# A change to a kernel

A Trainium2 kernel in raw Bass for eight cores. Each change is traced through the code before it is run; then its result is given, and at the end why.

## The inputs

From the reference program:

~~~python
kernel_name = 'mk_recurrent_d1_jaxref_1024_9c03bb'
def setup_inputs(seed: int = 0):
    np.random.seed(seed)
    _w = jnp.asarray
    def _L0_attn_setup():
        import jax, jax.numpy as jnp
        import numpy as np
        EMBED_DIM = 1024
        NUM_HEADS = 16
        HEAD_DIM = EMBED_DIM // NUM_HEADS
        BATCH = 2
        SEQ = 2048
        key = jax.random.key(seed)
        ks = jax.random.split(key, 9)
        f16 = jnp.float16
        def w(k):
            return (jax.random.normal(k, (EMBED_DIM, EMBED_DIM), dtype=jnp.float32) * 0.02).astype(f16)
        def b(k):
            return (jax.random.normal(k, (EMBED_DIM,), dtype=jnp.float32) * 0.02).astype(f16)
        hidden = (jax.random.normal(ks[0], (BATCH, SEQ, EMBED_DIM), dtype=jnp.float32) * 0.5).astype(f16)
        return {'hidden_states': hidden, 'wq': w(ks[1]), 'bq': b(ks[2]), 'wk': w(ks[3]), 'bk': b(ks[4]), 'wv': w(ks[5]), 'bv': b(ks[6]), 'wo': w(ks[7]), 'bo': b(ks[8])}
    _L0_attn_in = _L0_attn_setup()
    def _L0_ffn_setup():
        import jax, jax.numpy as jnp
        import numpy as np
        R = 64
        key = jax.random.key(seed)
        k1, k2, k3 = jax.random.split(key, 3)
        B, S, D_IN, D_OUT = (8, 4096, 1024, 1024)
        x = jax.random.normal(k1, (B, S, D_IN), dtype=jnp.float32)
        weight = jax.random.normal(k2, (D_OUT, D_IN), dtype=jnp.float32) * (1.0 / np.sqrt(D_IN))
        disha = jax.random.normal(k3, (R, D_OUT), dtype=jnp.float32) * 0.01
        return {'x': x, 'weight': weight, 'disha': disha}
    _L0_ffn_in = _L0_ffn_setup()
    _d = {
        "L0_attn_hidden_states": _L0_attn_in["hidden_states"],
        "L0_attn_wq": _L0_attn_in["wq"],
        "L0_attn_bq": _L0_attn_in["bq"],
        "L0_attn_wk": _L0_attn_in["wk"],
        "L0_attn_bk": _L0_attn_in["bk"],
        "L0_attn_wv": _L0_attn_in["wv"],
        "L0_attn_bv": _L0_attn_in["bv"],
        "L0_attn_wo": _L0_attn_in["wo"],
        "L0_attn_bo": _L0_attn_in["bo"],
        "L0_ffn_weight": _L0_ffn_in["weight"],
        "L0_ffn_disha": _L0_ffn_in["disha"],
    }
    _x0 = _d["L0_attn_hidden_states"]
    _d["L0_attn_hidden_states"] = jax.random.normal(jax.random.fold_in(jax.random.key(seed), 1), (8, 2048, 1024), dtype=_x0.dtype)
    del _x0
    return _d
~~~

## The kernel

This version passes the check below. Parts that the changes do not touch are left out, as marked.

~~~python
import numpy as np
import concourse.bass as bass
import concourse.mybir as mybir
from concourse.bass_utils import run_bass_kernel_spmd
from contextlib import ExitStack
F32 = mybir.dt.float32
F16 = mybir.dt.float16
AF = mybir.ActivationFunctionType
ALU = mybir.AluOpType
T, E, H, D = 2048, 1024, 16, 64
NP = 128
NTT = T // NP
ECH = E // NP
NTC = 4
NPAIR = H // 2
QW = 32
NPT = 4
LOG_SET = "natural_log_exp_and_others"
EXP_SET = "exp_and_others"
def batches():
    out, u = [], 0
    for tc in range(NTC):
        for p in range(NPAIR):
            for sc in range(0, 4 * tc + 4, 2):
                out.append((tc, p, [(u + i, sc + i, max(0, sc + i - 4 * tc) * NP) for i in range(2)]))
                u += 2
    return out
BS = batches()
UNITS = [(u, tc, p, sc, off) for tc, p, units in BS for u, sc, off in units]
FIRST = {}
LAST = {}
for _b, (_tc, _p, _units) in enumerate(BS):
    FIRST.setdefault((_tc, _p), _b)
    LAST[_tc, _p] = _b
def kq(tc, *pairs):
    return [(k, tc, p) for p in pairs for k in "KQ"]
GSPLIT = 18
def mix(a, b):
    keyed = [((i + 0.5) / len(a), 0, x) for i, x in enumerate(a)] + [((i + 0.5) / len(b), 1, x) for i, x in enumerate(b)]
    return [x for _, _, x in sorted(keyed, key=lambda y: y[:2])]
def tile_order():
    v = {(c, h): [("V", t, h) for t in range(4 * c, 4 * c + 4)] for c in range(NTC) for h in range(2)}
    g = [("G", t, h) for t in range(NTT) for h in range(2)]
    o = [("O", t, h) for t in range(NTT) for h in range(2)]
    out = v[0, 0] + kq(0, 0)
    out += kq(0, 1, 2) + v[0, 1] + kq(0, 3, 4, 5, 6, 7) + v[1, 0] + kq(1, 0, 1)
    out += kq(1, 2) + mix(kq(1, 3) + v[1, 1] + kq(1, 4, 5, 6, 7), g[0:8]) + v[2, 0] + kq(2, 0, 1)
    out += mix(kq(2, 2, 3) + v[2, 1] + kq(2, 4, 5, 6, 7), g[8:10]) + mix(g[10:GSPLIT] + v[3, 0], []) + kq(3, 0, 1)
    out += mix(kq(3, 2, 3) + v[3, 1] + kq(3, 4), g[GSPLIT:]) + kq(3, 5, 6, 7) + o
    return out
PACE = {0: 15.0, 1: 8.5, 2: 7.0, 3: 5.0}
EARLY = [("V", 2, 0), ("V", 3, 0)]
WINDOW = 4
def chunks(t):
    return ECH + (t[0] == "O" and t[1] >= 12)
class Plan:
    def __init__(self):
        self.tiles = tile_order()
        self.order = {e: [] for e in ("PE", "ACT", "DVE", "POOL", "SP")}
        self.free = dict.fromkeys(self.order, 0.0)
        self.done = {}
        self.waiting = {e: [] for e in self.order}
        self.dma_free = self.locked = 0.0
        self.bank = {}
        self.before = {}
        self.number = {}
        self.held = [None] * 8
        self.open = []
        self.next_s = self.next_pv = 0
        self.left = list(range(len(self.tiles)))
        self.chunks = 0
        self.quota, due = [], 0.0
        for tc, p, _ in BS:
# ... lines 74 to 77 left out
    def job(self, engine, token, us, rank, *after):
        self.waiting[engine].append([rank, len(self.waiting[engine]), token, us, list(after)])
    def side_work(self):
        job = self.job
        sizes = {"X": 0.25, "XR": 0.25, "XT": 0.5, "WV": 0.5, "WQK": 0.5, "WL": 0.25, "WO": 2.0, "D2": 0.25,
                 "CST": 0.15, "BV": 0.3, "BO": 0.25, "STO": 0.25}
        self.sizes = sizes
# ... lines 85 to 87 left out
        for tt in range(4, NTT):
# ... lines 89 to 94 left out
        for tt in range(4, NTT):
# ... lines 96 to 98 left out
        for tt in range(NTT):
            if tt >= 12:
                after = kq(3, *range(NPAIR)) + [(k, t, h) for k in "VG" for t in range(12, 16) for h in range(2)]
            elif tt >= 4:
                after = [("ADD", 2 * tt - 8), ("ADD", 2 * tt - 7)]
            else:
                after = [("LNA", 12 + tt)]
            job("SP", ("XR", tt), 0.45, 20, *after)
        for m in range(2 * NTT):
            job("SP", ("STO", m), 0.45, 10, ("ADD", m))
        for tt in range(NTT):
            late = [("Q", tt // 4 - 1, 2 + tt % 4)] if tt >= 8 else []
            job("DVE", ("SA", tt), 0.7, 0.5 if tt < 4 else 20 + tt, ("X", tt), *([("LNA", tt - 2)] if tt >= 2 else []), *late)
            job("DVE", ("STAT", tt), 0.95, 0.5 if tt < 4 else 20 + tt, ("SA", tt))
            if tt < 4:
                job("ACT", ("LNR", tt), 0.65, 0, ("STAT", tt))
            else:
                job("POOL", ("RSTD", tt), 1.0, 0.5, ("STAT", tt))
            job("DVE", ("LNA", tt), 0.6, 0 if tt < 4 else 19 + tt, ("LNR" if tt < 4 else "RSTD", tt),
                *([("T", tt - 2, 1) if tt - 2 < 4 else ("XT", tt - 2)] if tt >= 2 else []))
            if tt < 4:
                job("ACT", ("EVT", tt, 0), 0.62, 0, ("T", tt, 0))
                job("DVE", ("EVT", tt, 1), 0.62, 0, ("T", tt, 1))
        job("ACT", ("SET",), 1.3, 1, ("EVT", 3, 0), ("LNR", 3))
        job("DVE", ("BQ",), 0.2, 0.6, ("CST",), ("LNA", 1))
        job("DVE", ("D2H",), 0.7, 21, ("D2",))
        for i in range(2 * ECH):
            job("DVE", ("WEFF", i), 0.75, 22, ("WL", i), ("D2H",))
        for b, (tc, p, units) in enumerate(BS):
            for u, sc, off in units:
                job("ACT", ("E", u), 0.2 + 2 * (512 - off) * 0.835e-3, 2 + u * 1e-4, ("S", u),
                    *([("PV", b - NPT)] if b >= NPT else [("SET",)]))
                if sc >= 4 * tc:
                    job("POOL", ("MASK", u), 0.72, u * 1e-4, ("E", u))
        for k in range(32):
            tc, p = k // 8, k % 8
            rank = -1 + k * 1e-3
            job("DVE", ("N1", k), 0.7, rank, ("PV", LAST[tc, p]))
            job("DVE", ("N2", k), 0.85, rank, ("N1", k))
            job("DVE", ("N3", k), 0.68, rank, ("N2", k))
            job("DVE", ("N4", k), 0.72, rank, ("N3", k))
        g_before = []
        for n, t in enumerate(self.tiles):
            kind, i, j = t
            if kind in "KQV":
                if kind in "KQ" and i == 0:
                    job("ACT", ("EV",) + t, 0.66, 1 + n * 1e-3, t, ("BQ",))
                else:
                    job("DVE", ("EV",) + t, 0.75, n * 1e-3, t, *([("BV",)] if kind == "V" else []))
            elif kind == "G":
                job("ACT", ("TH", i, j), 0.64, 1 + n * 1e-3, t, *g_before[-2:-1])
                job("DVE", ("GM", i, j), 0.72, n * 1e-3, ("TH", i, j))
                g_before.append(("GM", i, j))
            else:
                m = 2 * i + j
                if m < 24:
                    job("DVE", ("OM", m), 0.72, n * 1e-3, t, ("BO",), *([("STO", m - 4)] if m >= 4 else [("EV", "Q", 3, 7)]))
                    job("DVE", ("OG", m), 0.72, n * 1e-3, ("OM", m), ("GM", i, j))
                    job("DVE", ("ADD", m), 0.72, n * 1e-3, ("OG", m), ("XR", i))
                else:
                    job("DVE", ("OM", m), 0.72, n * 1e-3, t, ("GM", i, j), ("EV", "Q", 3, 7))
                    job("DVE", ("ADD", m), 0.72, n * 1e-3, ("OM", m), ("XR", i))
    def ready(self, after):
        t = 0.0
        for a in after:
            if a not in self.done:
                return None
            t = max(t, self.done[a])
        return t
    def pick(self, engine):
        best, first = None, None
        known = []
        for at, w in enumerate(self.waiting[engine]):
            t = self.ready(w[4])
            if t is not None:
                t = max(t + 0.08, self.free[engine])
                known.append((t, w[0], w[1], at))
                first = t if first is None else min(first, t)
        for t, rank, nth, at in known:
            if t <= first + 0.02 and (best is None or (rank, nth) < best[:2]):
                best = (rank, nth, at)
        return (first, best[2]) if best else None
    def tile_needs(self, t, ec):
        kind, i, j = t
        half = ec // 4
        if kind == "V":
            return [("EVT", i, half) if i < 4 else ("XT", i), ("WV", j, half)]
        if kind in "KQ":
            return [("EVT", x, half) if x < 4 else ("XT", x) for x in range(4 * i, 4 * i + 4)] + [("WQK", 8 * i + j)]
        if kind == "G":
            return [("EVT", i, half) if i < 4 else ("XT", i), ("WEFF", 2 * ECH - 1)]
        e = ec - (i >= 12)
        return [("WO",), ("N4", 8 * (i // 4) + e)] if e >= 0 else [("BO",)]
    def pe_choices(self):
        out = []
        now = self.free["PE"]
        def add(rank, what, on, after, slack):
            t = self.ready(after)
            if t is not None:
                out.append((max(now, t + slack), rank, what, on))
        taken = {self.bank[x] for x, _ in self.open}
        n, half = divmod(self.number.get("T", 0), 2)
        if n < 4:
            add(0, "T", (n, half), [("LNA", n), ("CST",)] + ([("EVT", n - 2, half)] if n >= 2 else []), 0.1)
        b = self.next_s
        if b < len(BS):
# ... lines 205 to 207 left out
            if b:
                after += [("E", u) for u, _, _ in BS[b - 1][2]]
                if all(a in self.done for a in after):
                    early = min(0.225, self.done[after[-1]] - self.done[after[-2]])
            add(1 if self.chunks >= self.quota[b] else 4, "S", b, after, 0.1 - early)
        b = self.next_pv
        if b < len(BS):
            tc, p, units = BS[b]
            after = [("MASK" if sc >= 4 * tc else "E", u) for u, sc, _ in units]
            after += [("EV", "V", sc, p // 4) for _, sc, _ in units]
            if b == FIRST[tc, p] and 8 * tc + p:
                after.append(("N4", 8 * tc + p - 1))
            elif b == 0:
                after += [("EV",) + t for t in EARLY]
            add(2, "PV", b, after, 0.2)
        for n, ec in self.open:
            add(3, "MM", n, self.tile_needs(self.tiles[n], ec), 0.1)
        for place, n in enumerate(self.left[:WINDOW]):
            t = self.tiles[n]
# ... lines 227 to 229 left out
            for k in banks:
                if k not in taken:
# ... lines 232 to 234 left out
                    if 2 <= k < 6:
                        after.append(("E", len(UNITS) - 1))
                    if t[0] == "G" and t[1] < 13 and t[1] > 0:
                        c = (t[1] - 1) // 4
                        after += [x for x in kq(c, *range(8))] + [(w, t[1] - 1, h) for w in "VG" for h in range(2)]
                    add(3.5 + place * 0.02 + k * 0.002, "NEW", (n, k), after, 0.1)
        return out
    def pe_run(self, start, what, on):
# ... lines 243 to 248 left out
        elif what == "S":
            o.append(("S", on))
            us = 0.11
            for u, _, off in BS[on][2]:
                us += (512 - off) / 2400
                self.done["S", u] = start + us + 0.15
            self.free["PE"] = start + us + 0.11
# ... lines 256 to 282 left out
    def walk(self):
        while True:
# ... lines 285 to 314 left out
            else:
                self.done[token] = start + us
        assert not any(self.waiting.values()), {e: w[:3] for e, w in self.waiting.items()}
        assert not self.left and self.next_pv == len(BS) and not self.open
def build_program():
    nc = bass.Bass("TRN2", target_bir_lowering=False)
    plan = Plan()
    TILES = plan.tiles
    x_d = nc.dram_tensor("x", [T, E], F16, kind="ExternalInput").ap()
    wqk_d = nc.dram_tensor("wqk", [NPAIR, NP, 2 * ECH * NP], F16, kind="ExternalInput").ap()
    wv_d = nc.dram_tensor("wv", [2, NP, ECH, 512], F16, kind="ExternalInput").ap()
    wo_d = nc.dram_tensor("wo", [NP, ECH, E], F16, kind="ExternalInput").ap()
    wT_d = nc.dram_tensor("wT", [E, E], F32, kind="ExternalInput").ap()
    disha_d = nc.dram_tensor("disha", [64, E], F32, kind="ExternalInput").ap()
    bv_d = nc.dram_tensor("bv", [NP, E], F16, kind="ExternalInput").ap()
    bo_d = nc.dram_tensor("bo", [NP, E], F16, kind="ExternalInput").ap()
    cst_d = nc.dram_tensor("cst", [NP, 2 * NP + 2 * ECH], F16, kind="ExternalInput").ap()
    out_d = nc.dram_tensor("out", [T, E], F32, kind="ExternalOutput").ap()
    base = (nc.sbuf_base + 31) // 32 * 32
    top = nc.sbuf_top
    used = 0
    def at(name, shape, dtype, off=None):
        nonlocal used
        per = int(np.prod(shape[1:])) * mybir.dt.size(dtype)
        if off is None:
            off = used
            used += (per + 31) // 32 * 32
        assert base + off + per <= top, (name, off, per, top - base)
        return nc.alloc_sbuf_tensor_at(name, shape, dtype, offset=base + off)
    KT = at("KT", [NP, ECH, T], F16)
    V = at("V", [NP, NTT, E], F16)
    XG = at("XG", [NP, NTT + 1, ECH, NP], F16)
    o_QA = used
    QA = [at(f"QA{i}", [NP, ECH, 512], F16) for i in range(NTC - 1)]
# ... lines 349 to 356 left out
    PT = at("PT", [NP, NPT, 2, 2, 512], F16)
# ... lines 358 to 362 left out
    R = at("R", [NP, 512], F32)
# ... lines 364 to 382 left out
    D2 = at("D2", [NP, E], F32, o_QA + 2 * 8192 + 4096)
    xb = [at(f"xb{i}", [NP, 512], F32, o_wv + 8192 + 2048 * i) for i in range(4)]
    xb += [at(f"xb{4 + i}", [NP, 512], F32, o_wqk + 2048 * i if i < 6 else o_QA + 2048 * (i - 6)) for i in range(8)]
    def out_buffer(m):
        return xb[m % 4] if m < 24 else xb[4 + m - 24]
    def gate(tt, h):
        if tt < 13:
            return XG[:, tt, 4 * h:4 * h + 4, :].rearrange("p a b -> p (a b)")
        return (xn[0], xn[1], G15)[tt - 13][:, h * 512:(h + 1) * 512]
    def residual(tt):
        return XG[:, tt + 1, :, :].rearrange("p a b -> p (a b)") if tt >= 12 else xin[tt % 4][:]
    def keys(tc, ec):
        return XG[:, 4 * tc + 1:4 * tc + 5, ec, :]
    def nth(engine, kind):
        return {t[1:]: i + 1 for i, t in enumerate(x for x in plan.order[engine] if x[0] == kind)}
    n_ev = {k: {t[2:]: i + 1 for i, t in enumerate(x for x in plan.order["DVE"] if x[0] == "EV" and x[1] == k)} for k in "KQV"}
    n_eva = {t[1:]: i + 1 for i, t in enumerate(x for x in plan.order["ACT"] if x[0] == "EV")}
    n_gm, n_om, n_th = nth("DVE", "GM"), nth("DVE", "OM"), nth("ACT", "TH")
    n_mask, n_og = nth("POOL", "MASK"), nth("DVE", "OG")
    n_st = {t: i + 1 for i, t in enumerate(x for x in plan.order["DVE"] if x[0] in ("SA", "STAT"))}
    n_add = {m: v for (m,), v in nth("DVE", "ADD").items()}
    ends = [x[1] for x in plan.order["PE"] if x[0] == "MM" and x[2] == chunks(TILES[x[1]]) - 1]
    n_tile = {TILES[n]: i + 1 for i, n in enumerate(ends)}
    last_use = max(v for (k, i, j), v in n_tile.items() if k in "KQ" and i == 3 or k in "VG" and i >= 12)
    by_th = [t[1:] for t in plan.order["ACT"] if t[0] == "TH"]
    by_om = [t[1] for t in plan.order["DVE"] if t[0] == "OM"]
    assert [t[1:] for t in plan.order["DVE"] if t[0] == "GM"] == by_th
    assert by_om == list(range(2 * NTT))
    with ExitStack() as ctx:
        e = ctx.enter_context
        PSS = e(nc.psum_tensor("PSS", [NP, 4, 512], F32))
        PSO = e(nc.psum_tensor("PSO", [NP, 512], F32))
        PSR = e(nc.psum_tensor("PSR", [NP, 512], F32))
        PSF = e(nc.psum_tensor("PSF", [NP, 2, 512], F32))
        sem = lambda n: e(nc.semaphore(n))
        s_con, s_bv, s_bo, s_d2 = (sem(n) for n in ("s_con", "s_bv", "s_bo", "s_d2"))
        s_wv = [[sem(f"s_wv{h}{i}") for i in range(2)] for h in range(2)]
        s_wo = sem("s_wo")
        s_wqk = [sem(f"s_wqk{i}") for i in range(3)]
        s_wt = [sem(f"s_wt{i}") for i in range(2)]
        s_x = [sem(f"s_x{i}") for i in range(4)]
        s_xl = [sem(f"s_xl{i}") for i in range(4)]
        s_xt = [sem(f"s_xt{i}") for i in range(4)]
        s_cst, s_d2h, s_weff, s_bqk = sem("s_cst"), sem("s_d2h"), sem("s_weff"), sem("s_bqk")
        s_st, s_mv, s_ln, s_rstd, s_xn = (sem(n) for n in ("s_st", "s_mv", "s_ln", "s_rstd", "s_xn"))
        s_ve, s_rstdp = sem("s_ve"), sem("s_rstdp")
        s_t, s_evt = sem("s_t"), [sem(f"s_evt{i}") for i in range(2)]
        s_tile = sem("s_tile")
        s_ev = {k: sem(f"s_ev{k}") for k in "VKQ"}
        s_th, s_gm, s_om = sem("s_th"), sem("s_gm"), sem("s_om")
        s_s, s_exp, s_mask, s_pv = sem("s_s"), sem("s_exp"), sem("s_mask"), sem("s_pv")
        s_n1, s_n2a, s_n2b, s_n2c, s_n3, s_nrm = (sem(n) for n in ("s_n1", "s_n2a", "s_n2b", "s_n2c", "s_n3", "s_nrm"))
        s_og, s_addv, s_eva = sem("s_og"), sem("s_addv"), sem("s_eva")
        s_out = [sem(f"s_out{i}") for i in range(4)]
        s_outlast = sem("s_outlast")
        block = e(nc.Block())
        def ps(n):
            b = plan.bank[n]
            return PSF[:, b, :] if b < 2 else PSS[:, b - 2, :] if b < 6 else (PSO, PSR)[b - 6][:]
        psT = [PSS.ap().bitcast(F16)[:, i, 0:512] for i in range(4)]
        tri2 = bass.AP(cst.ap().tensor, cst.ap().offset + NP, [list(cst.ap().ap[0]), [0, 2], [1, NP]])
        @block.sync
        def sync_program(sp):
            for t in plan.order["SP"]:
                if t[0] == "X":
                    tt = t[1]
                    if tt >= 4:
                        sp.wait_ge(s_xn, tt - 3)
                    sp.dma_start(out=xin[tt % 4][:], in_=x_d[tt * NP:(tt + 1) * NP, :]).then_inc(s_x[tt % 4], 16)
                elif t[0] == "CST":
                    sp.dma_start(out=cst[:], in_=cst_d).then_inc(s_con, 16)
                elif t[0] == "BV":
                    sp.dma_start(out=bvb[:], in_=bv_d).then_inc(s_bv, 16)
                elif t[0] == "WV":
                    _, h, i = t
                    sp.dma_start(out=wv[:, h, 4 * i:4 * i + 4], in_=wv_d[h][:, 4 * i:4 * i + 4]).then_inc(s_wv[h][i], 16)
                elif t[0] == "WQK":
                    c = t[1]
                    if c >= 3:
                        sp.wait_ge(s_tile, max(n_tile[k, (c - 3) // 8, (c - 3) % 8] for k in "KQ"))
                    sp.dma_start(out=wqk[c % 3][:], in_=wqk_d[c % 8].rearrange(
                        "p (a e o) -> p a e o", a=2, e=ECH)).then_inc(s_wqk[c % 3], 16)
                elif t[0] == "D2":
                    sp.dma_start(out=D2[0:64, :], in_=disha_d).then_inc(s_d2, 16)
                    sp.dma_start(out=D2[64:128, :], in_=disha_d).then_inc(s_d2, 16)
                elif t[0] == "WL":
                    i, ec, h = t[1], t[1] // 2, t[1] % 2
                    if i >= 2:
                        sp.wait_ge(s_weff, i - 1)
                    sp.dma_start(out=wbuf[h][:], in_=wT_d[ec * NP:(ec + 1) * NP, h * 512:(h + 1) * 512]).then_inc(s_wt[h], 16)
                elif t[0] == "XT":
                    tt = t[1]
                    sp.wait_ge(s_xn, tt + 1)
                    sp.dma_start_transpose(out=XG[:, tt + 1, :, :], in_=xn[tt % 2][:]).then_inc(s_xt[tt % 4], 16)
                elif t[0] == "WO":
                    sp.wait_ge(s_tile, max(n_tile["G", NTT - 1, h] for h in range(2)))
                    sp.dma_start(out=wo[:], in_=wo_d).then_inc(s_wo, 16)
                elif t[0] == "BO":
                    sp.wait_ge(s_ev["V"], 2 * NTT)
                    sp.dma_start(out=bob[:], in_=bo_d).then_inc(s_bo, 16)
                elif t[0] == "XR":
                    tt = t[1]
                    if tt >= 12:
                        sp.wait_ge(s_tile, last_use)
                        sp.dma_start(out=residual(tt), in_=x_d[tt * NP:(tt + 1) * NP, :]).then_inc(s_xl[tt - 12], 16)
                        continue
                    if tt < 4:
                        sp.wait_ge(s_xn, 12 + tt + 1)
                    else:
                        sp.wait_ge(s_addv, max(n_add[2 * (tt - 4) + h] for h in range(2)))
                    sp.dma_start(out=xin[tt % 4][:], in_=x_d[tt * NP:(tt + 1) * NP, :]).then_inc(s_x[tt % 4], 16)
                elif t[0] == "STO":
                    m = t[1]
                    tt, h = m // 2, m % 2
                    sp.wait_ge(s_addv, n_add[m])
                    sp.dma_start(out=out_d[tt * NP:(tt + 1) * NP, h * 512:(h + 1) * 512],
                                 in_=out_buffer(m)[:]).then_inc(s_out[m % 4] if m < 24 else s_outlast, 16)
            for i in range(4):
                sp.wait_ge(s_out[i], 16 * 6)
            sp.wait_ge(s_outlast, 16 * 8)
        @block.tensor
        def tensor_program(pe):
            seen = {}
            def fresh(name, v):
                if seen.get(name, 0) >= v:
                    return False
                seen[name] = v
                return True
            def bank_free(who):
                t = plan.before[who]
                if t is None:
                    return
                if t[0] == "GM":
                    if fresh("gm", n_gm[t[1:]]):
                        pe.wait_ge(s_gm, n_gm[t[1:]])
                elif t[0] == "OM":
                    if fresh("om", n_om[t[1:]]):
                        pe.wait_ge(s_om, n_om[t[1:]])
                else:
                    evicted(*t[1:])
            def evicted(kind, i, j):
                if (kind, i, j) in n_eva:
                    if fresh("eva", n_eva[kind, i, j]):
                        pe.wait_ge(s_eva, n_eva[kind, i, j])
                elif fresh("ev" + kind, n_ev[kind][i, j]):
                    pe.wait_ge(s_ev[kind], n_ev[kind][i, j])
            def tokens(tt, half):
                if tt < 4:
                    if fresh(("evt", half), tt + 1):
                        pe.wait_ge(s_evt[half], tt + 1)
                elif fresh(("xt", tt % 4), 16 * (tt // 4)):
                    pe.wait_ge(s_xt[tt % 4], 16 * (tt // 4))
            pe.wait_ge(s_con, 16)
            for i in range(28):
                pe.matmul(PSS[:, i % 4, 0:NP], eye, eye, start=True, stop=True)
            for t in plan.order["PE"]:
                if t[0] == "T":
                    _, tt, half = t
                    if half == 0:
                        pe.wait_ge(s_xn, tt + 1)
                    if tt >= 2:
                        tokens(tt - 2, half)
                    for j in range(4 * half, 4 * half + 4):
                        ins = pe.transpose(psT[2 * (tt % 2) + half][:, j % 4 * NP:(j % 4 + 1) * NP], xn[tt % 2][:, j * NP:(j + 1) * NP], eye)
                    ins.then_inc(s_t, 1)
                elif t[0] == "MM":
                    _, n, ec = t
                    kind, i, j = TILES[n]
                    if ec == 0:
                        bank_free(n)
                        if 2 <= plan.bank[n] < 6 and fresh("exp", len(UNITS)):
                            pe.wait_ge(s_exp, len(UNITS))
                        if kind in "KQ":
                            c = 8 * i + j
                            if fresh(("wqk", c % 3), 16 * (c // 3 + 1)):
                                pe.wait_ge(s_wqk[c % 3], 16 * (c // 3 + 1))
                        if kind == "G" and fresh("weff", 2 * ECH):
                            pe.wait_ge(s_weff, 2 * ECH)
                    e = ec - (i >= 12)
                    if kind == "O" and e < 0 and fresh("bo", 16):
                        pe.wait_ge(s_bo, 16)
                    if kind == "O" and e >= 0 and fresh("wo", 16):
                        pe.wait_ge(s_wo, 16)
                    if ec % 4 == 0 and kind in "VG":
                        tokens(i, ec // 4)
# ... lines 568 to 570 left out
                    if kind == "V" and ec % 4 == 0 and fresh(("wv", j, ec), 16):
                        pe.wait_ge(s_wv[j][ec // 4], 16)
                    if kind == "O" and e >= 0 and fresh("nrm", 8 * (i // 4) + e + 1):
                        pe.wait_ge(s_nrm, 8 * (i // 4) + e + 1)
                    if kind == "V":
                        l, r = XG[:, i + 1, ec, :], wv[:, j, ec, :]
# ... lines 577 to 586 left out
                    for q in range(4):
                        ins = pe.matmul(ps(n)[QW * q:QW * q + QW, :], l[:, QW * q:QW * q + QW], r, start=ec == 0, stop=ec == chunks(TILES[n]) - 1)
                    if ec == chunks(TILES[n]) - 1:
                        ins.then_inc(s_tile, 1)
                elif t[0] == "S":
                    tc, p, units = BS[t[1]]
                    if t[1] == FIRST[tc, p]:
                        evicted("K", tc, p)
                        evicted("Q", tc, p)
                    for i, (u, sc, off) in enumerate(units):
                        if u >= 2 and fresh("exp", u - 1):
                            pe.wait_ge(s_exp, u - 1)
                        for h in range(2):
                            ins = pe.matmul(PSS[:, 2 * i + h, off:512],
                                            KT[64 * h:64 * h + 64, p, sc * NP:(sc + 1) * NP],
                                            QA[tc][64 * h:64 * h + 64, p, off:512], start=True, stop=True)
                        ins.then_inc(s_s, 1)
                elif t[0] == "PV":
                    tc, p, units = BS[t[1]]
                    k = 8 * tc + p
                    slot = t[1] % NPT
                    head, tail = t[1] == FIRST[tc, p], t[1] == LAST[tc, p]
                    if t[1] == 0:
                        for tile in EARLY:
                            evicted(*tile)
                    if head and k > 0 and fresh("nrm", k):
                        pe.wait_ge(s_nrm, k)
                    for i, (u, sc, off) in enumerate(units):
                        if sc >= 4 * tc:
                            if fresh("mask", n_mask[u,]):
                                pe.wait_ge(s_mask, n_mask[u,])
                        elif fresh("exp", u + 1):
                            pe.wait_ge(s_exp, u + 1)
                        evicted("V", sc, p // 4)
                        for q in range(4):
                            c = p * NP + QW * q
                            pe.matmul(PSO[QW * q:QW * q + QW, off:512], V[:, sc, c:c + QW], PT[:, slot, i, q // 2, off:512],
                                      start=head and i == 0, stop=tail and i == 1)
                    for h in range(2):
                        for i, (u, sc, off) in enumerate(units):
                            q = 2 * h + (i if tc else 0)
                            ins = pe.matmul(PSR[QW * q:QW * q + QW, off:512], ones[:], PT[:, slot, i, h, off:512],
                                            start=head and (i == 0 or tc > 0), stop=tail and (i == 1 or tc > 0))
                    ins.then_inc(s_pv, 1)
        @block.vector
        def vector_program(dve):
            for t in plan.order["DVE"]:
# ... lines 634 to 650 left out
                elif t[0] == "LNA":
# ... lines 652 to 661 left out
                    dve.tensor_scalar(xn[tt % 2][:], xin[tt % 4][:], mv[tt % 2][:, 0:1], rstd[tt % 2][:],
                                      ALU.subtract, ALU.mult).then_inc(s_xn, 1)
                elif t[0] == "BQ":
                    dve.wait_ge(s_con, 16)
                    dve.tensor_copy(bqk[:], bqk16).then_inc(s_bqk, 1)
                elif t[0] == "D2H":
                    dve.wait_ge(s_d2, 32)
                    dve.tensor_scalar(D2[:], D2[:], 0.5, None, ALU.mult).then_inc(s_d2h, 1)
                elif t[0] == "WEFF":
                    i, ec, h = t[1], t[1] // 2, t[1] % 2
# ... lines 672 to 674 left out
                    dve.wait_ge(s_wt[h], 16 * (ec + 1))
                    dve.scalar_tensor_tensor(Weff[:, ec, c], wbuf[h][:], 0.5, D2[:, c], ALU.mult, ALU.add).then_inc(s_weff, 1)
                elif t[0] == "EV":
                    _, kind, i, j = t
# ... lines 679 to 682 left out
                    if kind == "V":
                        c = slice(j * 512, (j + 1) * 512)
                        dve.tensor_tensor(V[:, i, c], ps(n), bvb[:, c], ALU.add).then_inc(s_ev["V"], 1)
                    elif kind == "K":
                        dve.tensor_scalar(KT[:, j, i * 512:(i + 1) * 512], ps(n), bqk[:, j:j + 1], None,
                                          ALU.add).then_inc(s_ev["K"], 1)
                    else:
                        if i == 2 and j == 0:
                            dve.wait_ge(s_weff, 2 * ECH)
                        dve.tensor_scalar(QA[i][:, j, :], ps(n), bqk[:, 8 + j:9 + j], None, ALU.add).then_inc(s_ev["Q"], 1)
                elif t[0] == "GM":
                    _, tt, h = t
# ... lines 695 to 698 left out
                    dve.scalar_tensor_tensor(gate(tt, h), th[by_th.index((tt, h)) % 2][:], 1.0, ps(n),
                                             ALU.add, ALU.mult).then_inc(s_gm, 1)
                elif t[0] == "OM":
                    m = t[1]
                    tt, h = m // 2, m % 2
# ... lines 704 to 709 left out
                    if m < 24:
                        if m == 0:
                            dve.wait_ge(s_bo, 16)
                        dve.tensor_tensor(out_buffer(m)[:], ps(n), bob[:, h * 512:(h + 1) * 512], ALU.add).then_inc(s_om, 1)
                    else:
                        dve.tensor_tensor(out_buffer(m)[:], ps(n), gate(tt, h), ALU.mult).then_inc(s_om, 1)
                elif t[0] == "OG":
                    m = t[1]
                    dve.wait_ge(s_om, n_om[m,])
                    dve.wait_ge(s_gm, n_gm[m // 2, m % 2])
                    dve.tensor_tensor(out_buffer(m)[:], out_buffer(m)[:], gate(m // 2, m % 2), ALU.mult).then_inc(s_og, 1)
                elif t[0] == "ADD":
                    m = t[1]
                    tt, h = m // 2, m % 2
                    if m < 24:
                        dve.wait_ge(s_og, n_og[m,])
                    else:
                        dve.wait_ge(s_om, n_om[m,])
                    if tt < 12:
                        dve.wait_ge(s_x[tt % 4], 16 * (tt // 4 + 5))
                    else:
                        dve.wait_ge(s_xl[tt - 12], 16)
                    dve.tensor_tensor(out_buffer(m)[:], out_buffer(m)[:], residual(tt)[:, h * 512:(h + 1) * 512], ALU.add).then_inc(s_addv, 1)
                elif t[0] == "N1":
                    k = t[1]
                    dve.wait_ge(s_pv, LAST[k // 8, k % 8] + 1)
                    if k > 0:
                        dve.wait_ge(s_n2b, k)
                    dve.transpose(T1[:], PSR[:]).then_inc(s_n1, 1)
                elif t[0] == "N2":
                    k = t[1]
                    part = lambda q: T1[QW * q:QW * q + QW, :].rearrange("p (j c) -> p j c", c=QW)[:, :, 0]
                    dve.wait_ge(s_n1, k + 1)
                    if k > 0:
                        dve.wait_ge(s_n2c, k)
                    if k < 8:
                        for q in range(4):
                            ins = dve.tensor_copy(S16[QW * q:QW * q + QW, :], part(q // 2 * 2))
                        ins.then_inc(s_n2b, 1)
                    else:
                        for q in range(4):
                            ins = dve.tensor_copy(X16[QW * q:QW * q + QW, :], part(q ^ 1))
                        ins.then_inc(s_n2a, 1)
                        dve.wait_ge(s_n2a, k - 7)
                        every = T1[:].rearrange("p (j c) -> p j c", c=QW)[:, :, 0]
                        dve.tensor_tensor(S16[:], every, X16[:], ALU.add).then_inc(s_n2b, 1)
                    dve.wait_ge(s_n2b, k + 1)
                    if k > 0:
# ... lines 758 to 767 left out
                elif t[0] == "N4":
                    k = t[1]
                    dve.wait_ge(s_n3, k + 1)
                    dve.tensor_tensor(QA[k // 8][:, k % 8, :], PSO[:], R[:], ALU.mult).then_inc(s_nrm, 1)
        @block.scalar
        def scalar_program(act):
            act.preload_act_table_set(LOG_SET)
            act.wait_ge(s_cst, 1)
            for t in plan.order["ACT"]:
                if t[0] == "LNR":
# ... lines 778 to 790 left out
                elif t[0] == "E":
                    u = t[1]
                    _, tc, p, sc, off = UNITS[u]
                    b, i = u // 2, u % 2
                    act.wait_ge(s_s, u + 1)
                    if b >= NPT and i == 0:
                        act.wait_ge(s_pv, b - NPT + 1)
                    act.activation(PT[:, b % NPT, i, :, off:512], PSS[:, 2 * i:2 * i + 2, off:512],
                                   AF.Exp, bias=-2.0, scale=0.125).then_inc(s_exp, 1)
                elif t[0] == "EV":
                    _, kind, i, j = t
# ... lines 802 to 805 left out
                    o = KT[:, j, 0:512] if kind == "K" else QA[0][:, j, :]
                    b = j if kind == "K" else 8 + j
                    act.activation(o, ps(n), AF.Identity, bias=bqk[:, b:b + 1]).then_inc(s_eva, 1)
                elif t[0] == "TH":
                    _, tt, h = t
                    n = TILES.index(("G", tt, h))
                    i = by_th.index((tt, h))
                    act.wait_ge(s_tile, n_tile["G", tt, h])
                    if i >= 2:
                        act.wait_ge(s_gm, i - 1)
                    act.activation(th[i % 2][:], ps(n), AF.Tanh).then_inc(s_th, 1)
        @block.gpsimd
        def gpsimd_program(pool):
            pool.memset(epsc[:], 1e-5).then_inc(s_cst, 1)
            pool.memset(half[:], -0.5)
            pool.memset(part[:], 1.0 / NP)
            pool.memset(ones[:], 1.0).then_inc(s_cst, 1)
            pool.wait_ge(s_cst, 2)
            pool.wait_ge(s_con, 16)
            for t in plan.order["POOL"]:
                if t[0] == "RSTD":
                    tt = t[1]
                    pool.wait_ge(s_mv, tt + 1)
                    pool.wait_ge(s_xn, tt - 1)
                    pool.tensor_tensor(lnv[tt % 2][:], mv[tt % 2][:, 1:2], epsc[:], ALU.add).then_inc(s_ve, 1)
                    pool.wait_ge(s_ve, tt - 3)
                    pool.tensor_tensor(rstd[tt % 2][:], lnv[tt % 2][:], half[:], ALU.pow).then_inc(s_rstdp, 1)
                elif t[0] == "MASK":
                    u = t[1]
                    _, tc, p, sc, off = UNITS[u]
                    pool.wait_ge(s_exp, u + 1)
                    a = PT[:, u // 2 % NPT, u % 2, :, off:off + NP]
                    pool.tensor_tensor(a, a, tri2, ALU.mult).then_inc(s_mask, 1)
    return nc
def make_inputs(inputs):
    f16 = np.float16
    x = np.asarray(inputs["L0_attn_hidden_states"])
    wq = np.asarray(inputs["L0_attn_wq"])
    wk = np.asarray(inputs["L0_attn_wk"])
    wv = np.asarray(inputs["L0_attn_wv"])
    wo = np.asarray(inputs["L0_attn_wo"])
    bq = np.asarray(inputs["L0_attn_bq"])
    bk = np.asarray(inputs["L0_attn_bk"])
    bv = np.asarray(inputs["L0_attn_bv"])
    bo = np.asarray(inputs["L0_attn_bo"])
    w = np.asarray(inputs["L0_ffn_weight"])
    disha = np.asarray(inputs["L0_ffn_disha"])
    def by_pair(a):
        return a.reshape(NPAIR, NP, ECH, NP).transpose(0, 3, 2, 1)
    def by_row(a):
        return np.ascontiguousarray(a.reshape(E, ECH, NP).transpose(2, 1, 0))
    common = dict(
        wqk=np.ascontiguousarray(np.stack([by_pair(wk), by_pair(wq)], axis=2)).reshape(NPAIR, NP, 2 * ECH * NP),
        wv=np.ascontiguousarray(by_row(wv).reshape(NP, ECH, 2, 512).transpose(2, 0, 1, 3)), wo=by_row(wo),
        wT=np.ascontiguousarray(w.T.astype(np.float32)),
        disha=np.ascontiguousarray(disha.astype(np.float32)),
        bv=np.ascontiguousarray(np.broadcast_to(bv.reshape(1, E), (NP, E))),
        bo=np.ascontiguousarray(np.broadcast_to(bo.reshape(1, E), (NP, E))),
        cst=np.ascontiguousarray(np.concatenate([np.eye(NP, dtype=f16), np.triu(np.ones((NP, NP), dtype=f16)),
                                                 bk.reshape(ECH, NP).T, bq.reshape(ECH, NP).T], axis=1)),
    )
    return [dict(x=np.ascontiguousarray(x[b]), **common) for b in range(8)]
def kernel(**inputs):
    in_maps = make_inputs(inputs)
    nc = build_program()
    res = run_bass_kernel_spmd(nc, in_maps, core_ids=list(range(8)))
    return np.stack([res.results[b]["out"] for b in range(8)], axis=0)
~~~

## The check

Each version is built for the chip and then run in the instruction-level simulator with its race detector on. The run must end, and the outputs must be finite and agree with the reference within bounds. A version can fail by a data race, a semaphore race, a deadlock, NaN or inf, wrong values, a read of memory that it has not written, or a refusal by the build. The simulator fills memory that was never written with NaN and refuses most reads of bytes that still belong to an earlier tile.

## Change 1, to the kernel above

~~~diff
--- before.py
+++ after.py
@@ -49,6 +49,7 @@
     out += mix(kq(3, 2, 3) + v[3, 1] + kq(3, 4), g[GSPLIT:]) + kq(3, 5, 6, 7) + o
     return out
 PACE = {0: 15.0, 1: 8.5, 2: 7.0, 3: 5.0}
+ADD_BY_POOL = (24, 26, 28)
 EARLY = [("V", 2, 0), ("V", 3, 0)]
 WINDOW = 4
 def chunks(t):
@@ -129,7 +130,7 @@
                 job("ACT", ("E", u), 0.2 + 2 * (512 - off) * 0.835e-3, 2 + u * 1e-4, ("S", u),
                     *([("PV", b - NPT)] if b >= NPT else [("SET",)]))
                 if sc >= 4 * tc:
-                    job("POOL", ("MASK", u), 0.72, u * 1e-4, ("E", u))
+                    job("DVE", ("MASK", u), 0.25, -2 + u * 1e-4, ("E", u))
         for k in range(32):
             tc, p = k // 8, k % 8
             rank = -1 + k * 1e-3
@@ -157,7 +158,10 @@
                     job("DVE", ("ADD", m), 0.72, n * 1e-3, ("OG", m), ("XR", i))
                 else:
                     job("DVE", ("OM", m), 0.72, n * 1e-3, t, ("GM", i, j), ("EV", "Q", 3, 7))
-                    job("DVE", ("ADD", m), 0.72, n * 1e-3, ("OM", m), ("XR", i))
+                    if m in ADD_BY_POOL:
+                        job("POOL", ("ADD", m), 1.25, 4 + m * 1e-3, ("OM", m), ("XR", i))
+                    else:
+                        job("DVE", ("ADD", m), 0.72, n * 1e-3, ("OM", m), ("XR", i))
     def ready(self, after):
         t = 0.0
         for a in after:
@@ -398,9 +402,9 @@
     n_ev = {k: {t[2:]: i + 1 for i, t in enumerate(x for x in plan.order["DVE"] if x[0] == "EV" and x[1] == k)} for k in "KQV"}
     n_eva = {t[1:]: i + 1 for i, t in enumerate(x for x in plan.order["ACT"] if x[0] == "EV")}
     n_gm, n_om, n_th = nth("DVE", "GM"), nth("DVE", "OM"), nth("ACT", "TH")
-    n_mask, n_og = nth("POOL", "MASK"), nth("DVE", "OG")
+    n_mask, n_og = nth("DVE", "MASK"), nth("DVE", "OG")
     n_st = {t: i + 1 for i, t in enumerate(x for x in plan.order["DVE"] if x[0] in ("SA", "STAT"))}
-    n_add = {m: v for (m,), v in nth("DVE", "ADD").items()}
+    n_add = {m: v for e in ("DVE", "POOL") for (m,), v in nth(e, "ADD").items()}
     ends = [x[1] for x in plan.order["PE"] if x[0] == "MM" and x[2] == chunks(TILES[x[1]]) - 1]
     n_tile = {TILES[n]: i + 1 for i, n in enumerate(ends)}
     last_use = max(v for (k, i, j), v in n_tile.items() if k in "KQ" and i == 3 or k in "VG" and i >= 12)
@@ -432,7 +436,7 @@
         s_th, s_gm, s_om = sem("s_th"), sem("s_gm"), sem("s_om")
         s_s, s_exp, s_mask, s_pv = sem("s_s"), sem("s_exp"), sem("s_mask"), sem("s_pv")
         s_n1, s_n2a, s_n2b, s_n2c, s_n3, s_nrm = (sem(n) for n in ("s_n1", "s_n2a", "s_n2b", "s_n2c", "s_n3", "s_nrm"))
-        s_og, s_addv, s_eva = sem("s_og"), sem("s_addv"), sem("s_eva")
+        s_og, s_addv, s_addp, s_eva = (sem(n) for n in ("s_og", "s_addv", "s_addp", "s_eva"))
         s_out = [sem(f"s_out{i}") for i in range(4)]
         s_outlast = sem("s_outlast")
         block = e(nc.Block())
@@ -494,7 +498,10 @@
                 elif t[0] == "STO":
                     m = t[1]
                     tt, h = m // 2, m % 2
-                    sp.wait_ge(s_addv, n_add[m])
+                    if m in ADD_BY_POOL:
+                        sp.wait_ge(s_addp, n_add[m])
+                    else:
+                        sp.wait_ge(s_addv, n_add[m])
                     sp.dma_start(out=out_d[tt * NP:(tt + 1) * NP, h * 512:(h + 1) * 512],
                                  in_=out_buffer(m)[:]).then_inc(s_out[m % 4] if m < 24 else s_outlast, 16)
             for i in range(4):
@@ -533,6 +540,7 @@
                 elif fresh(("xt", tt % 4), 16 * (tt // 4)):
                     pe.wait_ge(s_xt[tt % 4], 16 * (tt // 4))
             pe.wait_ge(s_con, 16)
+            pe.wait_ge(s_cst, 2)
             for i in range(28):
                 pe.matmul(PSS[:, i % 4, 0:NP], eye, eye, start=True, stop=True)
             for t in plan.order["PE"]:
@@ -730,6 +738,14 @@
                     else:
                         dve.wait_ge(s_xl[tt - 12], 16)
                     dve.tensor_tensor(out_buffer(m)[:], out_buffer(m)[:], residual(tt)[:, h * 512:(h + 1) * 512], ALU.add).then_inc(s_addv, 1)
+                elif t[0] == "MASK":
+                    u = t[1]
+                    _, tc, p, sc, off = UNITS[u]
+                    if u == 0:
+                        dve.wait_ge(s_con, 16)
+                    dve.wait_ge(s_exp, u + 1)
+                    a = PT[:, u // 2 % NPT, u % 2, :, off:off + NP]
+                    dve.tensor_tensor(a, a, tri2, ALU.mult).then_inc(s_mask, 1)
                 elif t[0] == "N1":
                     k = t[1]
                     dve.wait_ge(s_pv, LAST[k // 8, k % 8] + 1)
@@ -821,7 +837,6 @@
             pool.memset(part[:], 1.0 / NP)
             pool.memset(ones[:], 1.0).then_inc(s_cst, 1)
             pool.wait_ge(s_cst, 2)
-            pool.wait_ge(s_con, 16)
             for t in plan.order["POOL"]:
                 if t[0] == "RSTD":
                     tt = t[1]
@@ -830,12 +845,13 @@
                     pool.tensor_tensor(lnv[tt % 2][:], mv[tt % 2][:, 1:2], epsc[:], ALU.add).then_inc(s_ve, 1)
                     pool.wait_ge(s_ve, tt - 3)
                     pool.tensor_tensor(rstd[tt % 2][:], lnv[tt % 2][:], half[:], ALU.pow).then_inc(s_rstdp, 1)
-                elif t[0] == "MASK":
-                    u = t[1]
-                    _, tc, p, sc, off = UNITS[u]
-                    pool.wait_ge(s_exp, u + 1)
-                    a = PT[:, u // 2 % NPT, u % 2, :, off:off + NP]
-                    pool.tensor_tensor(a, a, tri2, ALU.mult).then_inc(s_mask, 1)
+                elif t[0] == "ADD":
+                    m = t[1]
+                    tt, h = m // 2, m % 2
+                    pool.wait_ge(s_om, n_om[m,])
+                    pool.wait_ge(s_xl[tt - 12], 16)
+                    pool.tensor_tensor(out_buffer(m)[:], out_buffer(m)[:], residual(tt)[:, h * 512:(h + 1) * 512],
+                                       ALU.add).then_inc(s_addp, 1)
     return nc
 def make_inputs(inputs):
     f16 = np.float16
~~~

### Trace

1. The hunks in order.
 - `ADD_BY_POOL = (24, 26, 28)`: a new constant.
 - Plan: `("MASK", u)` moves from POOL to DVE with rank -2.
 - Plan: `("ADD", m)` for m in 24, 26, 28 moves from DVE to POOL.
 - `n_mask` now counts in the DVE order; `n_add` merges counts from DVE and POOL.
 - A new semaphore `s_addp`.
 - SP `STO` picks `s_addp` or `s_addv`.
 - PE gains `pe.wait_ge(s_cst, 2)` at the start.
 - DVE gains the MASK branch: `PT` in place, `tri2`, `s_exp`, `s_mask`.
 - POOL loses `wait_ge(s_con, 16)` and MASK, and gains ADD on `out_buffer(m)` and `residual(tt)`.

2. Mask data path. The new lines are `dve.wait_ge(s_exp, u + 1)` and `dve.tensor_tensor(a, a, tri2, ALU.mult).then_inc(s_mask, 1)`.
 - u=0 (tc 0, sc 0, off 0): slot 0, half 0, columns 0:128 for both heads, after `s_exp` 1.
 - u=1 (sc 1, off 128): slot 0, half 1, columns 128:256, after `s_exp` 2.
 - The last unit has tc 3, p 7, sc 15, off 384, so the columns are 384:512, inside the 512.
 - The ACT write of the same bytes is `PT[:, b % NPT, i, :, off:512]` with +1 on `s_exp` in u order, so the wait covers the write it needs.

3. Can ACT overwrite a slot that is still being masked? E of batch b waits `s_pv` at b-3 (`b - NPT + 1`), which is PV of batch b-4. That PV waited `s_mask` at `n_mask[u,]` for each diagonal unit before reading. The chain is MASK, `s_mask`, PV, `s_pv`, E. Closed.

4. Is the count right on the new engine? `nth("DVE", "MASK")` numbers masks in the order in which DVE issues them, and DVE is the only incrementer of `s_mask` after the change. The Trainium skill's PSUM page says the VectorE queue is strict FIFO, so count n stands for the first n masks. `fresh("mask", ...)` skips only a wait for a count already seen. Even an order not monotone in u would be numbered consistently.

5. Who writes `tri2` before DVE reads it? It is in `cst`, loaded by SP with +16 on `s_con`. The wait stands only under `if u == 0`. Could another mask come first in the DVE order?
 - E(0) needs S(0), which needs the first K and Q tiles.
 - Evicting those on ACT is planned after `("BQ",)`, and BQ on DVE does `dve.wait_ge(s_con, 16)`.
 - So BQ precedes every mask in DVE program order, whichever mask is first. Closed.

6. Legality of the mask on VectorE. All three operands are fp16 in SBUF on 128 partitions starting at partition 0, shape [128, 2, 128]; `tri2` has a zero step for the head. Two SBUF inputs start in the same quadrant, so the skill's two-instruction hang rule for VectorE does not arise. Output and first input are the identical pattern; `tensor_tensor` has no 2-port mode, so the half-split overlap hazard is absent.

7. What left with the POOL mask? PE reads `ones` in PSR matmuls. Formerly the `s_mask` increment came from POOL after its memsets; now a DVE mask says nothing about `ones`. The replacement is `pe.wait_ge(s_cst, 2)`. `s_cst` receives +1 from the `epsc` memset and +1 from the `ones` memset, nothing else printed, so 2 needs both. POOL reaches these without any wait, so PE cannot hang there. `part` and `half` are memset between the two. A later DVE reader of a POOL constant behind `s_pv` is still ordered through PE; any earlier reader was ahead of the first mask and needed a wait of its own.

8. Does POOL still need `s_con`? RSTD reads `mv`, `epsc`, `lnv` and `half`; ADD reads output buffers and XG. Neither reads `cst`. Closed.

9. RSTD without masks between. tt=4 waits `s_mv` 5 and `s_xn` 3, writes `lnv[0]`, waits `s_ve` 1, writes `rstd[0]`. tt=6 reuses both after `s_xn` 5, which means LNA 4 has finished; the plan puts LNA 4 after RSTD 4. LNA's own wait is left out, but is untouched. tt=15 waits `s_xn` 14 and `s_ve` 12. The reuse waits are explicit and did not lean on masks for separation.

10. ADD on POOL. m=24: tt 12, h 0; m=26: tt 13, h 0; m=28: tt 14, h 0.
 - Buffers are `xb[4]`, `xb[6]`, `xb[8]`, written by OM on DVE with +1 on `s_om`; `pool.wait_ge(s_om, n_om[m,])` covers it.
 - The residual is `XG[:, tt + 1]`, slots 13, 14, 15, loaded by XR with +16 on `s_xl[tt - 12]`; the POOL wait is 16 on the same semaphore, used by one DMA.
 - DVE adds for m=25, 27, 29 only read the other halves of these slots and write `xb[5]`, `xb[7]`, `xb[9]`. No bytes are written twice.
 - Gates use XG slots up to 12, plus `xn` and `G15`, so slots 13 to 15 are not rewritten.

11. Legality on POOL: fp32 and fp16 inputs, fp32 output, all SBUF, 512 columns. No PSUM operand, because OM already evacuated the bank. The ordinary GPSIMD elementwise path computes in fp32, as the Trainium skill says of that engine. Each core reads only its own partitions, and OM's wait is cross-engine.

12. Counts after the split. POOL ADDs get 1 to 3 and DVE ADDs get 1 to 29 in their own orders. STO 24 waits on `s_addp`, STO 25 on `s_addv`. Does another user mix the two? XR for tt 4 to 11 uses `n_add[2 * (tt - 4) + h]`, m 0 to 15, all DVE, on `s_addv`. Buffers for m≥24 are distinct (eight of them), so no later OM waits for these adds in printed lines. SP ends with `s_outlast` 128 = 8 stores of 16, still all issued.

13. Is there a cycle between queues? The orders come from one time-stepped walk in which a job is picked only when its prerequisites are in `done`. MASK has E; ADD has OM and XR; STO has ADD. These match the new waits. A PV waiting on a mask has `("MASK", u)` among its plan needs. So the printed changes add no backward wait.

14. New timings can alter the plan and so the builder's asserts: `GM` order equal to `by_th`, and `by_om == list(range(2 * NTT))`. Both sets carry ranks by tile number, and TH is tied to the GM two back, but `walk`, the quota and bank choice are partly left out, so the exact order cannot be formed. This remains a residual risk without a printed line that breaks it.

15. Weighing. The riskiest loss was the hidden order of `ones` before PSR matmuls, closed by `pe.wait_ge(s_cst, 2)`. The riskiest new access is POOL's in-place add, closed by `s_om`, `s_xl` and `s_addp`. DVE masks are fenced by `s_exp` and `s_mask`. No fault was found; the forecast is a pass, with the plan's asserts the main doubt.

Verdict before the run: it passes the check (chance of passing: 86 in 100).

### Result

The version passed the check. It also gave the right result on a Trainium2 chip.

## Why change 1 passed

A near version failed with a data race:

~~~text
RaceCondition: Single-core race (core 0)
READ(ones_69) without proper synchronization with prior op WRITE(ones_69) which is Pool instruction #8, but this READ is only synchronized with Pool instructions through #5.
Prior Instruction I-11312 :  PL Memset out=[dt.float16@ones_69_set:[[32, 128], [1, 32]]] mode=Const constant=15360  update:S[s_cst]++1
Current Instruction I-732 :  PE Matmult out=[dt.float32@PSR_set:[[512, 32], [1, 512]]] in=[dt.float16@PT_56_set:[[8192, 128], [1, 512]], dt.float16@ones_69_set:[[32, 128], [1, 32]]] start_tensor_calc=True stop_tensor_calc=False tile_size=(128, 32) tile_position=(0, 0) 
~~~

From that version to this one:

~~~diff
--- before.py
+++ after.py
@@ -541,4 +541,5 @@
                     pe.wait_ge(s_xt[tt % 4], 16 * (tt // 4))
             pe.wait_ge(s_con, 16)
+            pe.wait_ge(s_cst, 2)
             for i in range(28):
                 pe.matmul(PSS[:, i % 4, 0:NP], eye, eye, start=True, stop=True)
~~~

The easiest place to break was the read of `ones[:]` in the `PSR` matmuls. In the passing kernel the first PV batch waited on `s_mask`, which POOL raised after its own `pool.wait_ge(s_cst, 2)`, so the mask carried the order of the `ones` memset to PE. Change 1 moves MASK to DVE, and a DVE mask, which waits on `s_exp` (and, at u=0, `s_con`), says nothing about POOL's `ones` memset.

The near version lacked only `pe.wait_ge(s_cst, 2)`. Its message names the pair: the POOL Memset of `ones_69`, Pool instruction #8, and PE matmul I-732, synchronised only through #5. Four memsets in a row (`epsc`, `half`, `part`, `ones`) fit #5 to #8, so the surviving order is likely that of `epsc`, reaching PE through `act.wait_ge(s_cst, 1)` and ACT's increments.

`s_cst` gains one from `epsc` and one from `ones`, and POOL reaches both with no wait, so the count of 2 requires the `ones` memset and cannot hang PE. The deciding rule, from the message and the code: a consumer must wait on the producer's completion, directly or through a chain. The moved adds hold by `s_om`, `s_xl` and `s_addp`.

The trace in hindsight. The forecast was right. Step 7 decided it: it saw that the order of `ones` went with the POOL masks and that the new PE wait replaces it, which is what the near version's race shows. Recounted, the slots, the `s_pv` count, the `s_xn` and `s_ve` values, XG slots 13 to 15, the 3 and 29 adds and the 128 on `s_outlast` agree with the code. Steps 5, 13 and 14 leaned on the left-out `walk`; step 5 also closes without it, since PE waits on `s_con` before any S and thus before any `s_exp`. The pass settles the doubts of steps 13 and 14 about cycles and the order asserts for this plan; the chip also gave the right result.

To carry over. When work moves from one engine to another, list what else its semaphore ordered, such as constants the old engine had written earlier, and check that each reader of them still waits, directly or through a chain, for a count that covers their write.
